# A change to a kernel

A Trainium2 kernel in Tile. Each change is traced through the code before it is run; then its result is given, and at the end why.

## The inputs

From the reference program:

~~~python
kernel_name = 'mk_seq_preln_d2_jaxref_r8_3889a9'
~~~

The reference program's inputs, by name, type and shape:

~~~text
L0_attn_x: float32 [4, 512, 256]
L0_attn_w_project: float32 [768, 256]
L0_attn_w_out: float32 [256, 256]
L0_ffn_router_w: float32 [2048, 256]
L0_ffn_router_b: float32 [2048]
L0_ffn_expert_w: float32 [8, 256, 256]
L0_ffn_expert_b: float32 [8, 256]
L1_attn_w_qkv: float32 [3072, 256]
L1_attn_w_proj: float32 [256, 2048]
L1_ffn_gate_W_packed: int32 [2048, 128]
L1_ffn_gate_scales: float32 [2048, 8]
L1_ffn_up_W_packed: int32 [2048, 128]
L1_ffn_up_scales: float32 [2048, 8]
L1_ffn_down_W_packed: int32 [256, 1024]
L1_ffn_down_scales: float32 [256, 64]
~~~

## The kernel

This version passes the check below. Parts that the changes do not touch are left out, as marked.

~~~python
from contextlib import ExitStack
import concourse.bass as bass
import concourse.tile as tile
from concourse import mybir
from concourse._compat import with_exitstack
from concourse.masks import make_identity
F32 = mybir.dt.float32
BF16 = mybir.dt.bfloat16
I32 = mybir.dt.int32
AF = mybir.ActivationFunctionType
ALU = mybir.AluOpType
AX = mybir.AxisListType
PSUM = bass.MemoryType.PSUM
P = 128
HID = 256
NS, NB = 4, 512
NT = 16
NC = 4
NBLK = 4
EPS = 1e-5
NEG = -1.0e30
NH0 = 16
NE = 8
NKV, HPK = 4, 4
SCALE1 = 1.0 / (128.0**0.5)
NJ = 8
# ... lines 27 to 45 left out
):
    nc = tc.nc
    const = ctx.enter_context(tc.tile_pool(name="const", bufs=1))
    xres = const.tile([P, NT, HID], F32, name="xres")
    def load_x(j):
        nc.sync.dma_start(
            out=xres[:, 4 * j : 4 * j + 4, :], in_=x[:, 4 * j : 4 * j + 4, :]
        )
# ... lines 54 to 57 left out
    in_order.enter_context(tc.manual_schedule(engines=order))
    ident = const.tile([P, P], F32, name="ident")
    make_identity(nc, ident)
    minus_half = const.tile([P, 4], F32, name="minus_half")
    nc.vector.memset(minus_half, -0.5)
    half_t = const.tile([P, 1], F32, name="half_t")
    nc.vector.memset(half_t, 0.5)
    minus_12 = const.tile([P, 1], F32, name="minus_12")
    nc.vector.memset(minus_12, -12.0)
    last_16 = const.tile([P, 1], F32, name="last_16")
    nc.vector.tensor_scalar(last_16, ident[:, P - 1 : P], 16.0, None, ALU.mult)
    mask32 = const.tile([P, 32], F32, name="mask32")
# ... lines 70 to 72 left out
    fold8 = const.tile([P, 8], F32, name="fold8")
# ... lines 74 to 76 left out
    mask8 = const.tile([P, NS, 8], F32, name="mask8")
    nc.vector.tensor_copy(mask8, fold8.unsqueeze(1).to_broadcast([P, NS, 8]))
    dn = ctx.enter_context(ExitStack())
    ps_dn = dn.enter_context(tc.tile_pool(name="dn", bufs=2, space=PSUM))
    w_ffn0 = ctx.enter_context(ExitStack())
    wa = w_ffn0.enter_context(tc.tile_pool(name="w_ffn0", bufs=1, side="right"))
    rw = wa.tile([P, 2, NE, HID], F32, name="rw")
    ew = wa.tile([P, 2, NE, HID], F32, name="ew")
    b1 = w_ffn0.enter_context(tc.tile_pool(name="f0_1", bufs=1, side="right"))
    b2 = w_ffn0.enter_context(tc.tile_pool(name="f0_2", bufs=2, side="right"))
    b5 = w_ffn0.enter_context(tc.tile_pool(name="f0_5", bufs=5, side="right"))
    slot = 0
    def need(engine, cost, gap=0, cond=None):
        return engine, cost, gap, cond
    class Stream:
        def __init__(self, gen):
            self.gen, self.last = gen, slot
            self.next = next(gen, None)
        def ready(self, left):
            if self.next is None:
                return False
            engine, cost, gap, cond = self.next
            return left[engine] > 0 and slot >= self.last + gap and (cond is None or cond())
        def go(self):
            engine, cost = self.next[:2]
            self.last = slot
            self.next = next(self.gen, None)
            return engine, cost
    streams = []
    deferred = []
    def defer(emit, slots=1):
        deferred.append((slot + slots, emit))
    left = {"PE": 0.0, "DVE": 0.0}
    def fill(**budget):
        nonlocal slot
        slot += 1
        for due in [d for d in deferred if d[0] <= slot]:
            deferred.remove(due)
            due[1]()
        for engine, b in budget.items():
            left[engine] = min(left[engine], 0.0) + b
        again = True
        while again:
            again = False
            for stream in list(streams):
                while stream.ready(left):
                    engine, cost = stream.go()
                    left[engine] -= cost
                    again = True
                if stream.next is None:
                    streams.remove(stream)
    normed = []
    def norm_pieces(j, pool, small, out, deinterleave=False, cond=None):
        yield need("DVE", 1.0, cond=lambda: not normed and (cond is None or cond()))
        normed.append(j)
        st = small.tile([P, 4, 6], F32, tag="ln_st", name=f"ln_st{j}")
        mv = small.tile([P, 4, 2], F32, tag="ln_mv", name=f"ln_mv{j}")
        rs = small.tile([P, 4], F32, tag="ln_rs", name=f"ln_rs{j}")
        for t in range(4):
            if t == 2:
                yield need("DVE", 1.0)
            nc.vector.bn_stats(st[:, t, :], xres[:, 4 * j + t, :])
            nc.vector.bn_aggr(mv[:, t, :], st[:, t, :])
        yield need("DVE", 0.2)
        v = small.tile([P, 4], F32, tag="rs_v", name=f"rs_v{j}")
        nc.vector.tensor_scalar(v, mv[:, :, 1], EPS, None, ALU.add)
        nc.gpsimd.tensor_tensor(rs, v, minus_half, ALU.pow)
        xn = pool.tile([P, 4, HID], F32, tag="xn", name=f"xn{j}")
        for t in range(4):
            if t % 2 == 0:
                yield need("DVE", 0.9, not t)
            src, dst = xres[:, 4 * j + t, :], xn[:, t, :]
            if deinterleave:
                src = src.rearrange("p (k two) -> p two k", two=2)
                dst = dst.rearrange("p (two k) -> p two k", two=2)
            nc.vector.tensor_scalar(
                dst, src, mv[:, t, 0:1], rs[:, t : t + 1], ALU.subtract, ALU.mult
            )
        out.append(xn)
    def layernorm(j, pool, small, deinterleave=False):
        out = []
        for _ in norm_pieces(j, pool, small, out, deinterleave):
            pass
        normed.clear()
        return out[0]
    def transposed(xn, hc, ps_pool, tag, name):
        ps = ps_pool.tile([P, 4, P], F32, tag=tag, name=name)
        for t in range(4):
            nc.tensor.transpose(ps[:, t, :], xn[:, t, hc * P : (hc + 1) * P], ident)
        return ps
    def normed_T(j, pool, small, ps_pool, tag, deinterleave=False, out_pool=None):
        xn = layernorm(j, pool, small, deinterleave)
        xT = (out_pool or pool).tile([P, 2, 512], F32, tag="xT", name=f"xT{j}")
        for hc in range(2):
            ps = transposed(xn, hc, ps_pool, tag, f"xT_ps{j}_{hc}")
            nc.scalar.copy(xT[:, hc, :], ps.rearrange("p t q -> p (t q)"))
        return xT
    def add_residual(g, ps):
        nc.vector.tensor_tensor(xres[:, g, :], xres[:, g, :], ps, ALU.add)
    xTs = {}
    def dense(ps, g, w, pair):
        xT = xTs[g // 4]
        for hc in range(2):
            nc.tensor.matmul(
                ps, lhsT=xT[:, hc, (g % 4) * P : (g % 4 + 1) * P],
                rhs=w[:, hc, 2 * pair : 2 * pair + 2, :].rearrange("p e o -> p (e o)"),
                start=hc == 0, stop=hc == 1,
            )
    loaded, folded = {}, set()
    def fold_pieces():
        for i, w in enumerate((rw, ew)):
            for c in range(4):
                yield need(
                    "DVE", 1.4, cond=lambda i=i, c=c: slot >= loaded.get((i, c), slot) + 3
                )
                ps = ps_dn.tile([P, 2, HID], F32, tag="dn", name=f"fold{i}_{c}")
                nc.tensor.matmul(
                    ps.rearrange("p e o -> p (e o)"), lhsT=sel[:, 4 * i + c, :], rhs=bp,
                    start=True, stop=True,
                )
                for hc in range(2):
                    to = w[:, hc, 2 * c : 2 * c + 2]
                    nc.vector.tensor_tensor(to, to, ps, ALU.add)
                folded.add((i, c))
    logits, weights, halves = {}, {}, {}
    products_left = 8 * NT
    def hidden_pieces(b):
        out = []
        done = (4 * b - 5, 1)
        last = b == NBLK - 1
        yield from norm_pieces(b, b1, b2, out, cond=lambda: b < 2 or done in halves)
        xT = b2.tile([P, 2, 512], F32, tag="xT", name=f"xT{b}")
        for hc in range(2):
            yield need("PE", 0.5, 0 if hc else 1 + last)
            ps = transposed(out[0], hc, ps_dn, "dn", f"xT_ps{b}_{hc}")
            ps = ps.rearrange("p t q -> p (t q)")
            if hc:
                nc.scalar.activation(xT[:, hc, :], ps, AF.Identity, bias=last_16)
            else:
                nc.scalar.copy(xT[:, hc, :], ps)
        normed.clear()
        xTs[b] = xT
    def logit_pieces():
        nonlocal products_left
        for g in range(NT):
            for pair in range(4):
                yield need(
                    "PE", 1.85,
                    cond=lambda g=g, pair=pair, at=(g - 0.9 + 0.22 * pair if g > 1 else 0.0):
                    g // 4 in xTs and (0, pair) in folded and (g < 2 or g - 2 in weights) and made() >= at,
                )
                if not pair:
                    lg = b2.tile([P, NE, HID], F32, tag="lg", name=f"lg{g}")
                ps = ps_dn.tile([P, 512], F32, tag="dn", name=f"lg_ps{g}_{pair}")
                dense(ps, g, rw, pair)
                products_left -= 1
                nc.scalar.copy(
                    lg[:, 2 * pair : 2 * pair + 2, :].rearrange("p e o -> p (e o)"), ps
                )
            logits[g] = lg, slot
    def result_pieces():
        nonlocal products_left
        for h in range(NT):
            for pair in range(4):
                yield need(
                    "PE", 1.85,
                    cond=lambda h=h, pair=pair: (1, pair) in folded
                    and h in weights and weights[h][1] < slot
                    and (pair < 2 or added.get((h, 0), slot) < slot)
                    and (pair or not h or added.get((h - 1, 1), slot) < slot)
                    and (made() >= h + 1 + 0.22 * pair or not logits),
                )
                c = weights[h][0]
                if pair % 2 == 0:
                    part = b1.tile([P, 4, HID], F32, tag="part", name=f"part{h}_{pair}")
                ps = ps_dn.tile([P, 2, HID], F32, tag="dn", name=f"eo{h}_{pair}")
                dense(ps.rearrange("p e o -> p (e o)"), h, ew, pair)
                products_left -= 1
# ... lines 255 to 260 left out
    def made():
        return steps_made / 17
    def counted(pieces):
        nonlocal steps_made
        for piece in pieces:
            yield piece
            steps_made += 1
    added = {}
    def addition_pieces():
        for g in range(NT):
            for half in range(2):
                yield need(
                    "DVE", 1.55,
                    cond=lambda k=(g, half): k in halves and halves[k][1] < slot,
                )
                part = halves[g, half][0]
# ... lines 277 to 281 left out
    def weight_pieces():
        tt, stt = nc.vector.tensor_tensor, nc.vector.scalar_tensor_tensor
        lessers = []
        for g in range(NT):
            yield need("DVE", 1.25, cond=lambda: g in logits and logits[g][1] < slot)
            d = logits[g][0]
            hi4 = b1.tile([P, 4, HID], F32, tag="hi4", name=f"hi4_{g}")
            lo4 = b1.tile([P, 4, HID], F32, tag="lo4", name=f"lo4_{g}")
            m2 = b1.tile([P, HID], F32, tag="m2", name=f"m2_{g}")
            gap = b1.tile([P, HID], F32, tag="gap", name=f"gap_{g}")
            th = b1.tile([P, HID], F32, tag="th", name=f"th_{g}")
            w1 = b1.tile([P, HID], F32, tag="w1", name=f"w1_{g}")
            c1 = b2.tile([P, NE], F32, tag="c1", name=f"c1_{g}")
            sums = b2.tile([P, NE + 1], F32, tag="sums", name=f"sums_{g}")
# ... lines 296 to 310 left out
            tt(gap, gap, m2, ALU.subtract)
            def lesser(th=th, gap=gap, w1=w1):
                nc.scalar.activation(th, gap, AF.Tanh, scale=0.5)
                nc.scalar.activation(w1, th, AF.Identity, bias=half_t, scale=0.5)
                lessers.append(th)
            defer(lesser, 2)
            for e in (0, 4):
                yield need("DVE", 1.25)
                tt(
                    d[:, e : e + 4], d[:, e : e + 4],
                    m2.unsqueeze(1).to_broadcast([P, 4, HID]), ALU.subtract,
                )
            yield need("DVE", 0.7, 1, cond=lambda: lessers)
            lessers.clear()
            owing = b5.tile([P, HID], F32, tag="owing", name=f"owing_{g}_")
            nc.vector.tensor_scalar(gap, gap, 0.0, -1.0, ALU.is_equal, ALU.mult)
            stt(owing, th, -1.0, gap, ALU.add, ALU.add)
            nc.vector.memset(sums[:, NE : NE + 1], 0.0)
            for e in range(NE):
                def sum_up(e=e, owing=owing, sums=sums, g=g):
                    spare = b2.tile([P, HID], BF16, tag="spare", name=f"spare_{g}_{e}")
                    nc.scalar.activation(
                        spare, owing, AF.Relu, scale=-1.0, accum_out=sums[:, e : e + 1]
                    )
                defer(sum_up)
                yield need("DVE", 0.95, cond=lambda: len(deferred) < 4)
                junk = b2.tile([P, HID], BF16, tag="junk", name=f"junk_{g}_{e}")
                stt(junk, d[:, e], 0.0, w1, ALU.is_gt, ALU.mult, accum_out=c1[:, e : e + 1])
                if e < NE - 1:
                    less = b5.tile([P, HID], F32, tag="owing", name=f"owing_{g}_{e}")
                    stt(less, d[:, e], 0.0, owing, ALU.is_equal, ALU.add)
                    owing = less
            yield need("DVE", 0.3, 1)
            tt(sums[:, :NE], sums[:, :NE], sums[:, 1:], ALU.subtract)
            stt(c1, sums[:, :NE], 0.5, c1, ALU.mult, ALU.add)
            weights[g] = c1, slot
            del logits[g]
    normed_first = []
    with ExitStack() as l0:
        w0 = l0.enter_context(tc.tile_pool(name="w_l0", bufs=1))
        a1 = l0.enter_context(tc.tile_pool(name="l0_1", bufs=1))
        a2 = l0.enter_context(tc.tile_pool(name="l0_2", bufs=2))
        a3 = l0.enter_context(tc.tile_pool(name="l0_3", bufs=3))
        ps_sc = l0.enter_context(tc.tile_pool(name="l0_sc", bufs=5, space=PSUM))
        ps_mm = l0.enter_context(tc.tile_pool(name="l0_mm", bufs=1, space=PSUM))
        wp = w0.tile([P, 2, 768], F32, name="wp")
        for hc in range(2):
            eng = nc.sync if hc else nc.scalar
            eng.dma_start(out=wp[:, hc, :], in_=w_project[hc * P : (hc + 1) * P, :])
        shift_row = mask32[:, 0:1]
        qk = w0.tile([P, 4, NBLK + 2, NS, P], F32, name="qk")
        maxes = [w0.tile([P, 4, 4, 32], F32, name=f"mx{i}") for i in range(2)]
        va = w0.tile([P, NBLK * NS * NH0 * 17 + 15], F32, name="va")
        per_block = NS * NH0 * 17
        wo = w0.tile([P, 2, HID], F32, name="wo")
        def blank(j, i):
            keys = qk[:, :, j].rearrange("p g s q -> p g (s q)")
            if i == 4:
                to = va.shape[1] if j == NBLK - 1 else (j + 1) * per_block
                nc.gpsimd.memset(va[:, j * per_block : to], 1.0)
                nc.gpsimd.memset(keys[96:97], 1.0)
            elif i:
                nc.gpsimd.memset(keys[32 * i - 32 : 32 * i - 31], 1.0)
            else:
                nc.gpsimd.memset(keys, 0.0)
        nc.vector.memset(va[:, :per_block], 1.0)
        nc.gpsimd.tensor_copy(
            qk[:, :, 0].rearrange("p g s q -> p g (s q)"),
            shift_row.unsqueeze(1).to_broadcast([P, 4, 512]),
        )
        nc.gpsimd.memset(qk[:, :, NBLK].rearrange("p g s q -> p g (s q)"), 0.0)
        ident_h = w0.tile([P, P], BF16, name="ident_h")
        nc.gpsimd.tensor_copy(ident_h, ident)
        later = w0.tile([P, P], BF16, name="later")
        nc.gpsimd.memset(later, 0.0)
        nc.gpsimd.affine_select(
            out=later, in_=later, compare_op=ALU.is_ge, fill=NEG,
            base=0, pattern=[[-1, P]], channel_multiplier=1,
        )
        bs = a3.tile([P, 2, 512], F32, tag="pt", name="bs")
        nc.sync.dma_start(out=bs[0:96], in_=bias)
        rows = b1.tile([P, 12, P], BF16, tag="part", name="rows")
        sel = rows[:, :8]
        bp = rows[:, 8:].rearrange("p i q -> p (i q)")
        def blanks(xn):
            after = b2.tile([P, 1], F32, tag="rs_v", name="after")
            nc.gpsimd.tensor_copy(after, xn[:, 3, 0:1])
            for i in range(2):
                nc.gpsimd.memset(maxes[i], 0.0)
# ... lines 400 to 403 left out
            br = a3.tile([P, 512], F32, tag="pt", name="br")[0:96]
            bh = a1.tile([P, 512], BF16, tag="oq", name="bh")[0:96]
# ... lines 406 to 417 left out
        def load_pair(w, dram, n):
            e, hc = divmod(n, 2)
            tc.keep_in_program_order(
                nc.sync.dma_start(
                    out=w[:, hc, 2 * e : 2 * e + 2],
                    in_=dram[hc * P : (hc + 1) * P, 2 * e : 2 * e + 2],
                )
            )
        def project(j, xT, half, stage, i):
            at = 256 * (1 - i) + 128 * half
            ps = ps_dn.tile([P, 512], F32, tag="dn", name=f"qk_ps{j}_{half}_{i}")
            for hc in range(2):
                nc.tensor.matmul(
                    ps, lhsT=wp[:, hc, at : at + P],
                    rhs=xT[:, hc].rearrange("p s q -> p (s q)"), start=hc == 0, stop=hc == 1,
                )
            nc.scalar.copy(stage[:, i], ps)
            if i:
                to = 4 + j % 2
                for r in range(8):
                    h = 32 * (r % 4)
                    eng = nc.scalar if j == 0 and r % 2 else nc.sync
                    eng.dma_start(
                        out=qk[h + 1 : h + 17, 2 * half + r // 4, j : to + 1 : to - j].rearrange(
                            "p i s q -> p i (s q)"
                        ),
                        in_=stage[16 * r : 16 * r + 16],
                    )
        def values(j, xT, s):
            ps = ps_dn.tile([P, 2, HID], F32, tag="dn", name=f"v_ps{j}_{s}")
            for i in range(2):
                for hc in range(2):
                    nc.tensor.matmul(
                        ps[:, i], lhsT=xT[:, hc, s + i], rhs=wp[:, hc, 512:768],
                        start=hc == 0, stop=hc == 1,
                    )
            at = j * per_block
            to = va[:, at : at + per_block].rearrange("p (s h d) -> p s h d", s=NS, d=17)
            nc.scalar.copy(
                to[:, s : s + 2, :, 0:16], ps.rearrange("p s (h d) -> p s h d", d=16)
            )
        def prepare(j):
            out = []
            yield from norm_pieces(j, b1, b2, out)
            if not j:
                blanks(out[0])
            xT = a1.tile([P, 2, NS, P], F32, tag="xT0", name=f"xT0_{j}")
            for hc in range(2):
                yield need("PE", 0.5, 1 - hc)
                ps = transposed(out[0], hc, ps_dn, "dn", f"x0_ps{j}_{hc}")
                nc.scalar.copy(
                    xT[:, hc].rearrange("p s (g b) -> p s g b", b=8),
                    ps.rearrange("p t q -> p (t q)").rearrange(
                        "p (g s b) -> p s g b", s=NS, b=8
                    ),
                )
            normed.clear()
            for half in range(2):
                if j or half:
                    stage = a1.tile([P, 2, 512], F32, tag="stage", name=f"stage{j}_{half}")
                else:
                    stage = b2.tile([P, NE, HID], F32, tag="lg", name="stage0")
                    stage = stage.rearrange("p e o -> p (e o)")[:, :1024].rearrange(
                        "p (i q) -> p i q", i=2
                    )
                for i in range(2):
                    yield need("PE", 1.75, 0 if half or i else 1)
                    project(j, xT, half, stage, i)
                if half == (not j):
                    for s in (0, 2):
                        yield need("PE", 1.75)
                        values(j, xT, s)
        AHEAD = 400
        batches = []
        for j in range(NBLK):
            n = (4, 2, 1, 1)[j]
            for s in range(NS):
                batches += [(j, s, range(g, g + n)) for g in range(0, 4, n)]
        NBT = len(batches)
        open_scores = {}
        def queries(j, g):
            return qk[:, g, 4 + j % 2]
        def greatest(n):
            j, s, gs = batches[n]
            nk = (j + 1) * P
            tiles = [ps_sc.tile([P, 512], F32, tag="sc", name=f"s1_{n}_{h}") for h in range(4)]
            for b, g in enumerate(gs):
                for h in range(4):
                    r = slice(32 * h, 32 * h + 32)
                    nc.tensor.matmul(
                        tiles[h][:, b * nk : (b + 1) * nk].rearrange("p (c k) -> p c k", k=P),
                        lhsT=queries(j, g)[r, s], rhs=qk[r, g, : j + 1, s, :],
                        start=b == 0, stop=False,
# ... lines 511 to 528 left out
        def shift(n):
            j, s, gs = batches[n]
            ps = ps_mm.tile([P, 4, P], F32, tag="mm", name=f"mxT_{n}")
            for b in range(len(gs)):
                nc.tensor.transpose(
                    ps[:, b], maxes[n % 2][:, b].rearrange("p h d -> p (h d)"), ident
                )
            g, nb = gs[0], len(gs)
            q = qk[:, g : g + nb, 4 + j % 2, s, :]
            nc.vector.tensor_tensor(q, q, ps[:, :nb], ALU.subtract)
        powers_of = {}
        def powers(n):
            j, s, gs = batches[n]
            nk, nb = (j + 1) * P, len(gs)
            tiles = [ps_sc.tile([P, 512], F32, tag="sc", name=f"s2_{n}_{h}") for h in range(4)]
# ... lines 544 to 551 left out
                            start=True, stop=True,
                        )
            powers_of[n] = []
            for pair in range(2):
                pt = a3.tile([P, 2, 512], F32, tag="pt", name=f"pt_{n}_{pair}")
                for i in range(2):
                    nc.scalar.activation(
                        pt[:, i, : nb * nk], tiles[2 * pair + i][:, : nb * nk], AF.Exp, scale=0.25
                    )
                last = pt[:, :, : nb * nk].rearrange("p h (b k) -> p h b k", b=nb)[
                    :, :, :, j * P :
                ]
                pattern = [[0, 2], [0, nb], [1, P]]
                if nb == 1:
                    last, pattern = last[:, :, 0], [[0, 2], [1, P]]
                nc.gpsimd.affine_select(
                    out=last, in_=last, compare_op=ALU.is_ge, fill=0.0,
                    base=0, pattern=pattern, channel_multiplier=-1,
                )
                powers_of[n].append(pt)
        avs_of = {}
        def mixed(n):
            j, s, gs = batches[n]
            nb = len(gs)
            av = ps_mm.tile([P, 4, P], F32, tag="mm", name=f"av_{n}")
            for b, g in enumerate(gs):
                for c in range(j + 1):
                    for r in range(4):
                        at = c * per_block + (s * NH0 + 4 * g + r) * 17
                        of = (b * (j + 1) + c) * P
                        nc.tensor.matmul(
                            av[32 * r : 32 * r + 32, b], lhsT=va[:, at : at + 32],
                            rhs=powers_of[n][r // 2][:, r % 2, of : of + P],
                            start=b == 0 and c == 0, stop=b == nb - 1 and c == j,
                        )
            del powers_of[n]
            if gs[0] == 0:
                avs_of[j, s] = a2.tile([P, 4, P], F32, tag="avs", name=f"avs_{j}_{s}")
            nc.scalar.copy(avs_of[j, s][:, gs[0] : gs[0] + nb], av[:, :nb])
        aTs = {}
        def divided(j, s):
            yield need("PE", 0.5, 1)
            avs = avs_of.pop((j, s))
            ps = ps_dn.tile([P, NH0, 32], F32, tag="dn", name=f"av_T{j}_{s}")
            for g in range(4):
                nc.tensor.transpose(
                    ps[:, 4 * g : 4 * g + 4].rearrange("p h d -> p (h d)"), avs[:, g], ident
                )
            rden = a2.tile([P, NH0], F32, tag="rden", name=f"rden_{j}_{s}")
            oq = a1.tile([P, NH0, 16], F32, tag="oq", name=f"oq_{j}_{s}")
            yield need("DVE", 0.7, 1)
            nc.vector.reciprocal(rden, ps[:, :, 16])
            nc.vector.tensor_tensor(
                oq, ps[:, :, 0:16], rden.unsqueeze(2).to_broadcast([P, NH0, 16]), ALU.mult
            )
            yield need("PE", 0.3, 1)
            if not s:
                aTs[j] = a1.tile([P, 2, 16, NS, 8], F32, tag="aT", name=f"aT{j}")
            ps = ps_dn.tile([P, 2, P], F32, tag="dn", name=f"oq_T{j}_{s}")
            for k in range(2):
                nc.tensor.transpose(
                    ps[:, k], oq[:, 8 * k : 8 * k + 8].rearrange("p h d -> p (h d)"), ident
                )
            nc.scalar.copy(aTs[j][:, :, :, s, :], ps.rearrange("p k (g b) -> p k g b", b=8))
            if s < NS - 1:
                return
            for t in (0, 2):
                yield need("PE", 1.75, 1)
                ps = ps_dn.tile([P, 2, HID], F32, tag="dn", name=f"o0_{j}_{t}")
                for i in range(2):
                    for k in range(2):
                        nc.tensor.matmul(
                            ps[:, i],
                            lhsT=aTs[j][:, k, 4 * (t + i) : 4 * (t + i) + 4].rearrange(
                                "p g s b -> p (g s b)"
                            ),
                            rhs=wo[:, k, :], start=k == 0, stop=k == 1,
                        )
                yield need("DVE", 0.7, 1)
                both = xres[:, 4 * j + t : 4 * j + t + 2, :]
                nc.vector.tensor_tensor(both, both, ps, ALU.add)
            fold_at = streams.index(fold) if fold in streams else len(streams) - 4
            streams.insert(fold_at, Stream(hidden_pieces(j)))
        ps = ps_mm.tile([P, 4, P], F32, tag="mm", name="idle")
        for i in range(3):
            nc.tensor.matmul(
                ps.rearrange("p b q -> p (b q)"), lhsT=ident, rhs=wp[:, 0, :512],
                start=not i, stop=i == 2,
            )
        load_x(1)
        for piece in prepare(0):
            pass
        nc.sync.dma_start(out=wo, in_=w_out.rearrange("(k p) o -> p k o", p=P))
        greatest(0)
        mask(0)
        fold = Stream(fold_pieces())
        streams += [
            fold, Stream(addition_pieces()), Stream(counted(weight_pieces())), Stream(result_pieces()),
            Stream(logit_pieces()),
        ]
        for n in range(NBT):
            j, s, gs = batches[n]
            if (not n or batches[n - 1][0] != j) and j + 1 < NBLK:
                inputs = Stream(prepare(j + 1))
                streams.insert(0, inputs)
            if n + 1 < NBT and batches[n + 1][0] != j:
                while inputs.next is not None:
                    fill(PE=2.0, DVE=2.0)
            with tc.high_priority(offset=AHEAD):
                if n + 1 < NBT:
                    greatest(n + 1)
                shift(n)
                if n + 1 < NBT:
                    mask(n + 1)
            fill(PE=(4.0, 2.0, 1.8, 1.6)[j], DVE=2.6)
            with tc.high_priority(offset=AHEAD):
                if n:
                    mixed(n - 1)
                powers(n)
            if n and batches[n - 1][2][-1] == 3:
                streams.insert(0, Stream(divided(*batches[n - 1][:2])))
            fill(PE=(4.0, 2.4, 2.2, 2.0)[j], DVE=2.6)
            if n < 8:
                w, dram = (rw, router_w) if n < 4 else (ew, expert_w)
                load_pair(w, dram, 2 * n % 8)
                load_pair(w, dram, 2 * n % 8 + 1)
                loaded[n // 4, n % 4] = slot
            if 1 <= n < 11:
                blank(2 + (n - 1) // 5, (n - 1) % 5)
            if n in (2, 6):
                load_x(n // 4 + 2)
        mixed(NBT - 1)
        streams.insert(0, Stream(norm_pieces(0, b1, b2, normed_first)))
        last = Stream(divided(*batches[NBT - 1][:2]))
        streams.insert(0, last)
        while last.next is not None:
            fill(PE=2.0, DVE=2.6)
    def dequant_pieces(pool, once, n, packed, scales, to, defer=defer):
        wi = pool.tile([P, 2, HID], I32, tag="dq_w", name=f"dq_w{n}")
        sc = pool.tile([P, 2, HID], F32, tag="dq_s", name=f"dq_s{n}")
        for i in range(2):
            nc.sync.dma_start(out=wi[:, i], in_=packed[i])
            for b in range(8):
                nc.sync.dma_start(out=sc[16 * b : 16 * b + 16, i], in_=scales[i](b))
        mi = once.tile([P, 2, 2, HID], I32, tag="dq_m", name=f"dq_m{n}")
        si = once.tile([P, 2, 2, HID], I32, tag="dq_i", name=f"dq_i{n}")
        a = once.tile([P, 2, 2, HID], F32, tag="dq_a", name=f"dq_a{n}")
        over = once.tile([P, 2, 2, HID], F32, tag="dq_b", name=f"dq_b{n}")
        sign = once.tile([P, 2, 2, HID], F32, tag="dq_c", name=f"dq_c{n}")
        ts, stt, tt = (
            nc.vector.tensor_scalar, nc.vector.scalar_tensor_tensor, nc.vector.tensor_tensor
        )
        yield need("DVE", 0.9)
        ts(mi[:, :, 0], wi, 7, None, ALU.bitwise_and)
        ts(mi[:, :, 1], wi, 4, 7, ALU.logical_shift_right, ALU.bitwise_and)
        defer(lambda: nc.scalar.activation(over, mi, AF.Relu, bias=minus_12, scale=2.0))
        yield need("DVE", 0.9)
        ts(si[:, :, 0], wi, 8, None, ALU.bitwise_and)
        ts(si[:, :, 1], wi, 4, 8, ALU.logical_shift_right, ALU.bitwise_and)
        defer(lambda: nc.scalar.activation(sign, si, AF.Identity, bias=half_t, scale=-0.125), 2)
        yield need("DVE", 1.25)
        stt(a, mi, 4.0, mi, ALU.max, ALU.add)
        yield need("DVE", 1.25, 1)
        stt(a, a, -4.0, over, ALU.add, ALU.add)
        yield need("DVE", 1.25, 1)
        tt(a, a, sign, ALU.mult)
        yield need("DVE", 1.3)
        tt(to, a, sc.unsqueeze(2).to_broadcast([P, 2, 2, HID]), ALU.mult)
    firsts = []
    def gate_up(ps, w, xT, jj, par):
        for half in range(2):
            nc.tensor.matmul(
                ps, lhsT=wgu[:, w, half, jj, par * P : (par + 1) * P], rhs=xT[:, half, :],
                start=half == 0, stop=half == 1,
            )
    with ExitStack() as l1:
        in_order.enter_context(tc.manual_schedule(engines={mybir.EngineType.Activation}))
        wb = l1.enter_context(tc.tile_pool(name="w_l1", bufs=1))
        wqkv = wb.tile([P, 2, NKV, HPK + 2, P], F32, name="wqkv")
        for kv, i in [(slice(None), slice(HPK + 1, HPK + 2))] + [
            (slice(kv, kv + 1), slice(0, HPK + 1)) for kv in range(NKV)
# ... lines 733 to 739 left out
        wpj = wb.tile([P, NKV * HPK, HID], F32, name="wpj")
        nc.sync.dma_start(out=wpj, in_=w_proj.rearrange("(e p) h -> p e h", p=P))
        c1 = l1.enter_context(tc.tile_pool(name="l1_1", bufs=1))
        c2 = l1.enter_context(tc.tile_pool(name="l1_2", bufs=2))
        ps_a = l1.enter_context(tc.tile_pool(name="l1_a", bufs=4, space=PSUM))
        ps_y = l1.enter_context(tc.tile_pool(name="l1_y", bufs=1, space=PSUM))
        seen = mask8.rearrange("p s b -> p (s b)").unsqueeze(1).to_broadcast([P, 16, 32])
        state = {}
        def into_T(out, to, name):
            for hc in range(2):
                yield need("PE", 0.5, 0 if hc else 2)
                ps = transposed(out[0], hc, ps_dn, "dn", f"{name}_ps{hc}")
                nc.scalar.copy(to[:, hc, :], ps.rearrange("p t q -> p (t q)"))
            normed.clear()
        def start_pieces(j):
            out = [] if j else normed_first
            if j:
                yield from norm_pieces(j, c1, c1, out, cond=lambda: (4 * j + 3, 1) in added)
            xT = c2.tile([P, 2, 512], F32, tag="xT", name=f"xT1_{j}")
            yield from into_T(out, xT, f"xT1_{j}")
            v = c2.tile([P, 4, NKV, P], F32, tag="v", name=f"v{j}")
            for t in range(4):
                yield need("PE", 1.75, 0 if t else 1)
                ps = ps_dn.tile([P, 512], F32, tag="dn", name=f"v1_ps{j}_{t}")
                for hc in range(2):
# ... lines 765 to 770 left out
        def project1(p, h):
            j, kv = divmod(p, NKV)
            xT = state[j][0]
            if not h:
                qT = c1.tile([P, HPK, 512], F32, tag="qT", name=f"qT{p}")
                kT = c1.tile([P, 512], F32, tag="kT", name=f"kT1_{p}")
                state["qk"] = qT, kT
            qT, kT = state["qk"]
            ps = ps_dn.tile([P, 512], F32, tag="dn", name=f"qk1_ps{p}_{h}")
            for hc in range(2):
# ... lines 781 to 783 left out
                )
            nc.scalar.copy(kT if h == HPK else qT[:, h, :], ps)
        def score(p):
            qT, kT = state.pop("qk")
            ps = ps_dn.tile([P, 4, HPK, 32], F32, tag="dn", name=f"s1_{p}")
            for t in range(4):
                for c in range(NC):
                    at = t * P + 32 * c
                    nc.tensor.matmul(
                        ps[32 * c : 32 * c + 32, t], lhsT=kT[:, at : at + 32],
                        rhs=qT[:, :, at : at + 32], start=True, stop=True,
                    )
            state["s"] = ps
        def softmax_1(p):
            ps = state.pop("s")
            sm = c1.tile([P, 16, 32], F32, tag="sm", name=f"sm{p}")
# ... lines 800 to 803 left out
            sc = c1.tile([P, 16, 4], F32, tag="sc", name=f"sc{p}")
# ... lines 805 to 808 left out
            mx = c1.tile([P, 16], F32, tag="mx", name=f"mx1_{p}")
            ex = c1.tile([P, 16, 4], F32, tag="ex", name=f"ex{p}")
# ... lines 811 to 815 left out
        def softmax_exp():
            ex, mx, sc = state["ex"]
            nc.scalar.activation(ex, sc, AF.Exp, scale=SCALE1)
        def softmax_2(p):
# ... lines 820 to 825 left out
            full = c1.tile([P, 16, NS, 8], F32, tag="full", name=f"full{p}")
# ... lines 827 to 831 left out
            pT = c1.tile([P, 4, HPK, 32], F32, tag="pT", name=f"pT{p}")
# ... lines 833 to 836 left out
        def mix(p):
            j, kv = divmod(p, NKV)
            v, pT = state[j][1], state.pop("p")
            avs = [
                ps_a.tile([P, 4, HPK, 32], F32, tag="a", name=f"a_{p}_{c}") for c in range(NC)
# ... lines 842 to 848 left out
            oT = c2.tile([P, HPK, 512], F32, tag="oT", name=f"oT{p}")
# ... lines 850 to 852 left out
        def mixed_out(n):
            for _ in range(n):
                state["a"].pop(0)()
        def output(p, t):
            j, kv = divmod(p, NKV)
            ys = state[j][2]
            if not kv and t % 2 == 0:
                ys.append(ps_y.tile([P, 2, HID], F32, tag=f"y{t // 2}", name=f"o1_{j}_{t}"))
            last = kv == NKV - 1
            for h in range(HPK):
                nc.tensor.matmul(
                    ys[t // 2][:, t % 2], lhsT=state["o"][:, h, t * P : (t + 1) * P],
                    rhs=wpj[:, HPK * kv + h, :],
                    start=kv == 0 and h == 0 and t % 2 == 0,
                    stop=last and h == HPK - 1 and t % 2 == 1,
                )
        def residuals(j):
            for i in range(2):
                both = xres[:, 4 * j + 2 * i : 4 * j + 2 * i + 2, :]
                nc.vector.tensor_tensor(both, both, state[j][2][i], ALU.add)
        def first_pieces(xT):
            out = []
            yield from norm_pieces(0, c1, c1, out, deinterleave=True)
            yield from into_T(out, xT, "xT2_0")
        def weight_in_pieces(dq, dq1):
            for q in range(NJ):
                yield from dequant_pieces(
                    dq, dq1, f"gu{q}",
                    [w[:, q].rearrange("p a k -> p (a k)") for w in (gate_w, up_w)],
                    [
                        lambda b, s=s: s[b : b + 1, q * 256 : (q + 1) * 256].to_broadcast([16, 256])
                        for s in (gate_s, up_s)
                    ],
                    wgu[:, :, :, q],
                )
        def first_products():
            for w in range(2):
                ps = ps_dn.tile([P, 512], F32, tag="dn", name=f"gu_first{w}")
                gate_up(ps, w, x_first, 0, 0)
                firsts.append(ps)
        NP = NBLK * NKV
        inputs = Stream(start_pieces(0))
        streams.insert(0, inputs)
        while inputs.next is not None:
            fill(PE=2.0, DVE=3.0)
        LAST = 2 * NKV
        share, freed = 0.0, False
        def between(dve=None):
            fill(PE=1.9 * share + 0.2, DVE=dve or 2.7 * share + 1.4)
        for p in range(-1, NP):
            j, kv = divmod(p, NKV)
            while p == LAST + 2 and (NT - 1, 1) not in added:
                fill(PE=2.0, DVE=3.0)
            if (NT - 1, 1) in added and not freed:
                freed = True
                w_ffn0.close()
                wc = ctx.enter_context(tc.tile_pool(name="w_ffn1", bufs=1, side="right"))
                wgu = wc.tile([P, 2, 2, NJ, 2 * P], F32, name="wgu")
                x_first = wc.tile([P, 2, 512], F32, name="x_first")
                dq = l1.enter_context(tc.tile_pool(name="l1_dq", bufs=2))
                dq1 = l1.enter_context(tc.tile_pool(name="l1_dq1", bufs=1))
                streams += [Stream(first_pieces(x_first)), Stream(weight_in_pieces(dq, dq1))]
            share = products_left / (9 * (LAST + 1 - p)) if p <= LAST else 0.0
            new = p + 1 < NP
            if p % NKV == 0 and j + 1 < NBLK:
                inputs = Stream(start_pieces(j + 1))
                streams.insert(0, inputs)
            if new and (p + 1) % NKV == 0:
                while inputs.next is not None:
                    fill(PE=2.0, DVE=3.0)
            for h in range(HPK + 1):
                if h == 2 and p >= 0:
                    mix(p)
                    mixed_out(2 if new else NC)
                    if not new:
                        first_products()
                if new:
                    project1(p + 1, h)
                    if h in (2, 3) and p >= 0:
                        mixed_out(1)
                    between()
            for t in range(4):
                if p >= 0:
                    output(p, t)
                if not t and new:
                    between()
                    score(p + 1)
                elif t == 1 and new:
                    softmax_1(p + 1)
                    between(1.2)
                    softmax_exp()
                elif t == 2 and new:
                    softmax_2(p + 1)
                    between()
                else:
                    between()
            if p >= 0 and kv == NKV - 1:
                residuals(j)
        while streams:
            fill(PE=2.0, DVE=3.0)
        in_order.close()
    with ExitStack() as f1:
        wd_p = f1.enter_context(tc.tile_pool(name="f1_w", bufs=1))
        d2 = f1.enter_context(tc.tile_pool(name="f1_2", bufs=2))
        d1 = f1.enter_context(tc.tile_pool(name="f1_1", bufs=1))
        d3 = f1.enter_context(tc.tile_pool(name="f1_3", bufs=3))
        ps_gu = f1.enter_context(tc.tile_pool(name="f1_gu", bufs=2, space=PSUM))
        ps_o = f1.enter_context(tc.tile_pool(name="f1_o", bufs=2, space=PSUM))
        wd = wd_p.tile([P, NJ, 2, HID], F32, name="wd")
        def inner(j):
            xT = normed_T(j, d2, d2, ps_dn, "dn", deinterleave=True) if j else x_first
            it = d2.tile([P, NJ, 2, 512], F32, tag="it", name=f"it{j}")
            for jj in range(NJ):
                for par in range(2):
                    n = f"{j}_{jj}_{par}"
                    if firsts:
                        gp, up = firsts
                        firsts.clear()
                    else:
                        gp = ps_gu.tile([P, 512], F32, tag="g", name=f"g_{n}")
                        up = ps_gu.tile([P, 512], F32, tag="u", name=f"u_{n}")
                        gate_up(gp, 0, xT, jj, par)
                        gate_up(up, 1, xT, jj, par)
                    sq = d3.tile([P, 512], F32, tag="sq", name=f"sq_{n}")
                    th = d3.tile([P, 512], F32, tag="th", name=f"th_{n}")
# ... lines 978 to 984 left out
                    )
                if j < 2 and jj % 4 == 3:
                    at = 4 * j + 2 * (jj // 4)
                    for _ in dequant_pieces(
# ... lines 989 to 994 left out
                    ):
                        pass
            return it
        def down(j, it):
            for t in range(4):
                ps = ps_o.tile([P, HID], F32, tag="o", name=f"y_{j}_{t}")
                for c in range(2 * NJ):
                    nc.tensor.matmul(
                        ps, lhsT=it[:, c // 2, c % 2, t * P : (t + 1) * P],
                        rhs=wd[:, c // 2, c % 2, :], start=c == 0, stop=c == 2 * NJ - 1,
                    )
                add_residual(4 * j + t, ps)
            nc.sync.dma_start(
                out=out[:, 4 * j : 4 * j + 4, :], in_=xres[:, 4 * j : 4 * j + 4, :]
            )
        pending = None
        for j in range(NBLK):
            it = inner(j)
            if pending is not None:
                down(*pending)
            pending = (j, it)
        down(*pending)
def kernel(**inputs):
# ... lines 1018 to 1021 left out
    def inner_units(m):
        m = m.reshape(*m.shape[:-1], NJ, P, 2)
        return np.swapaxes(m, -1, -2)
    def rows_thrice(*parts):
        m = np.zeros((96, len(parts), 512), np.float32)
        for i, part in enumerate(parts):
            for at in (0, 32, 64):
                m[at : at + 8, i] = np.concatenate(part)
        return m
    laid = {
        "x": a["L0_attn_x"].reshape(NS, NT, NC, 8, HID).transpose(2, 0, 3, 1, 4)
# ... lines 1033 to 1058 left out
    for name, m in laid.items():
        m = np.ascontiguousarray(m)
        arrays[f"in_{name}"] = m
        args.append(
            nc.dram_tensor(
# ... lines 1064 to 1066 left out
    args.append(nc.dram_tensor("out_0", (P, NT, HID), F32, kind="ExternalOutput").ap())
# ... lines 1068 to 1070 left out
    o = np.asarray(r.results[0]["out_0"]).reshape(NC, NS, 8, NT, HID)
    return np.ascontiguousarray(o.transpose(1, 3, 0, 2, 4)).reshape(NS, NB, HID)
~~~

## The check

Each version is built for the chip and then run in the instruction-level simulator with its race detector on. The run must end, and the outputs must be finite and agree with the reference within bounds. A version can fail by a data race, a semaphore race, a deadlock, NaN or inf, wrong values, a read of memory that it has not written, or a refusal by the build. The simulator fills memory that was never written with NaN and refuses most reads of bytes that still belong to an earlier tile. Tile gives a tile its slot at its first write; tiles of one tag take their slots in the order in which the code first writes them, while other ready work may be reordered; a deadlock over slots is found when the kernel is built.

## Change 1, to the kernel above

~~~diff
--- before.py
+++ after.py
@@ -126,6 +126,9 @@
                 if stream.next is None:
                     streams.remove(stream)
     normed = []
+    short = []
+    def bank_T(hc):
+        return short[0] if short and not hc else (ps_dn, "dn")
     def norm_pieces(j, pool, small, out, deinterleave=False, cond=None):
         yield need("DVE", 1.0, cond=lambda: not normed and (cond is None or cond()))
         normed.append(j)
@@ -208,7 +211,7 @@
         xT = b2.tile([P, 2, 512], F32, tag="xT", name=f"xT{b}")
         for hc in range(2):
             yield need("PE", 0.5, 0 if hc else 1 + last)
-            ps = transposed(out[0], hc, ps_dn, "dn", f"xT_ps{b}_{hc}")
+            ps = transposed(out[0], hc, *bank_T(hc), f"xT_ps{b}_{hc}")
             ps = ps.rearrange("p t q -> p (t q)")
             if hc:
                 nc.scalar.activation(xT[:, hc, :], ps, AF.Identity, bias=last_16)
@@ -351,8 +354,10 @@
         a1 = l0.enter_context(tc.tile_pool(name="l0_1", bufs=1))
         a2 = l0.enter_context(tc.tile_pool(name="l0_2", bufs=2))
         a3 = l0.enter_context(tc.tile_pool(name="l0_3", bufs=3))
-        ps_sc = l0.enter_context(tc.tile_pool(name="l0_sc", bufs=5, space=PSUM))
+        ps_sc = l0.enter_context(tc.tile_pool(name="l0_sc", bufs=4, space=PSUM))
         ps_mm = l0.enter_context(tc.tile_pool(name="l0_mm", bufs=1, space=PSUM))
+        ps_t = l0.enter_context(tc.tile_pool(name="l0_t", bufs=1, space=PSUM))
+        short.append((ps_t, "t"))
         wp = w0.tile([P, 2, 768], F32, name="wp")
         for hc in range(2):
             eng = nc.sync if hc else nc.scalar
@@ -464,7 +469,7 @@
             xT = a1.tile([P, 2, NS, P], F32, tag="xT0", name=f"xT0_{j}")
             for hc in range(2):
                 yield need("PE", 0.5, 1 - hc)
-                ps = transposed(out[0], hc, ps_dn, "dn", f"x0_ps{j}_{hc}")
+                ps = transposed(out[0], hc, *bank_T(hc), f"x0_ps{j}_{hc}")
                 nc.scalar.copy(
                     xT[:, hc].rearrange("p s (g b) -> p s g b", b=8),
                     ps.rearrange("p t q -> p (t q)").rearrange(
@@ -592,7 +597,7 @@
         def divided(j, s):
             yield need("PE", 0.5, 1)
             avs = avs_of.pop((j, s))
-            ps = ps_dn.tile([P, NH0, 32], F32, tag="dn", name=f"av_T{j}_{s}")
+            ps = ps_t.tile([P, NH0, 32], F32, tag="t", name=f"av_T{j}_{s}")
             for g in range(4):
                 nc.tensor.transpose(
                     ps[:, 4 * g : 4 * g + 4].rearrange("p h d -> p (h d)"), avs[:, g], ident
@@ -607,7 +612,7 @@
             yield need("PE", 0.3, 1)
             if not s:
                 aTs[j] = a1.tile([P, 2, 16, NS, 8], F32, tag="aT", name=f"aT{j}")
-            ps = ps_dn.tile([P, 2, P], F32, tag="dn", name=f"oq_T{j}_{s}")
+            ps = ps_t.tile([P, 2, P], F32, tag="t", name=f"oq_T{j}_{s}")
             for k in range(2):
                 nc.tensor.transpose(
                     ps[:, k], oq[:, 8 * k : 8 * k + 8].rearrange("p h d -> p (h d)"), ident
@@ -686,6 +691,7 @@
         streams.insert(0, last)
         while last.next is not None:
             fill(PE=2.0, DVE=2.6)
+        short.clear()
     def dequant_pieces(pool, once, n, packed, scales, to, defer=defer):
         wi = pool.tile([P, 2, HID], I32, tag="dq_w", name=f"dq_w{n}")
         sc = pool.tile([P, 2, HID], F32, tag="dq_s", name=f"dq_s{n}")
~~~

### Trace

1. The diff, hunk by hunk.
 - New list `short` and helper `bank_T(hc)`. It returns `short[0]` for hc 0 while the list is filled, else `(ps_dn, "dn")`.
 - `hidden_pieces`: transposes `xT_ps{b}_{hc}` take their PSUM tile from `bank_T(hc)`.
 - Pools of l0: `ps_sc` goes from 5 to 4 buffers. A new pool `ps_t` has bufs=1 and tag "t", and `short.append((ps_t, "t"))` is added.
 - `prepare`: `x0_ps{j}_{hc}` takes its tile from `bank_T(hc)`.
 - `divided`: `av_T{j}_{s}` moves from "dn" (2 buffers) to "t" (1 buffer).
 - `divided`: `oq_T{j}_{s}` moves likewise.
 - End of l0: `short.clear()`.

2. PSUM space. During l0 the pools hold dn 2, sc 4, mm 1 and t 1, which is 8 banks. The Trainium skill gives 8 banks of 2 KiB per partition. The largest tile in "t" is `[P, 4, P]` or `[P, NH0, 32]` in F32, 512 words, exactly one bank. `oq_T` is 256 words. It fits, and TensorE writes with VectorE or ScalarE reads of it are legal.

3. Use of `bank_T` outside l0. The last `divided` inserts `hidden_pieces(3)`, whose transposes may be emitted after l0 closes. `bank_T(hc)` is evaluated when each piece runs, and `short.clear()` stands inside the l0 block after its last `fill`. Later calls therefore fall back to "dn". The argument list `transposed(out[0], hc, *bank_T(hc), name)` matches `(xn, hc, ps_pool, tag, name)`. No name is used before it is bound.

4. Does `ps_sc` with 4 buffers block itself? Each of `greatest` and `powers` takes four tiles. In loop n the order is `greatest(n + 1)`, `shift(n)`, `mask(n + 1)`, then `powers(n)`. The tiles of `powers(n)` need those of `greatest(n + 1)` free, and their reader would be `mask(n + 1)`, emitted earlier; its body is left out, so that much is not settled. The tiles of `greatest(n + 2)` need those of `powers(n)` free, and these are read by the `AF.Exp` activations inside `powers(n)` itself. `shift` between them uses only "mm". Nothing printed makes a cycle here.

5. Does a single "t" slot suffice for `divided`? Its stages are as follows.
 - A, after `yield need("PE", 0.5, 1)`: transposes into `av_T` (tag "t").
 - B, after `yield need("DVE", 0.7, 1)`: `reciprocal(rden, ps[:, :, 16])`, then `tensor_tensor(oq, ps[:, :, 0:16], ...)`, the last reader of `av_T` and the first write of `oq`.
 - C, after `yield need("PE", 0.3, 1)`: transposes into `oq_T` (tag "t"), reading `oq`; then `nc.scalar.copy` frees `oq_T`.

 `oq` comes from `a1`, bufs=1, tag "oq". Within one call A, B, C is safe: B frees "t" before C takes it. The question is whether two calls overlap.

6. The slots by hand. `slot` starts at 0. `prepare(0)` is drained by a plain `for`, without `fill`. For j=0 the count is n=4, so batches 0 to 3 are `(0, s, range(0, 4))`, each ending in g=3.
 - n=0: fills make slots 1 and 2. `divided` is not inserted, since `if n and ...` fails.
 - n=1: the first fill is slot 3. `Stream(divided(0, 0))` is inserted at index 0 with `last`=3. The second fill is slot 4: 4 >= 3+1, so stage A emits `av_T0_0`, and `last`=4.
 - n=2: the extra `while inputs.next` does not run, because `batches[3][0]` is still 0. The first fill is slot 5: stage B emits the write of `oq_0_0`, and `last`=5. Then `Stream(divided(0, 1))` is inserted at index 0 with `last`=5. The second fill is slot 6.

7. Slot 6 in detail. `for stream in list(streams)` visits `divided(0, 1)` first: 6 >= 5+1, PE budget positive, so stage A emits `av_T0_1`. Its next piece wants DVE with gap 1, so it stops until slot 7. Then `divided(0, 0)` is visited: 6 >= 5+1, so stage C emits `oq_T0_0`.

 Could the budget prevent this? `left["PE"] = min(left, 0.0) + 4.0`. Overspend is at most one piece of 1.85, so at least 2.15 is there before the first stream. After 0.5 it is still positive, and stage C is ready. At slot 5 the DVE budget is likewise at least 2.6 minus one piece of at most 1.55, so stage B, at the front of the list, does run there.

 So the code writes `av_T0_1` before `oq_T0_0`, both in tag "t".

8. Following the slots.
 - `av_T0_1` takes the only "t" slot once `av_T0_0` (and any `x0_ps` or `xT_ps` tile before it) is released.
 - `oq_T0_0` comes later in the same tag, so it waits for `av_T0_1` to be released.
 - `av_T0_1` is released only after `tensor_tensor(oq, ...)` of (0, 1), which writes `oq_0_1`.
 - `oq_0_1` needs the single "oq" slot of `a1`, still held by `oq_0_0`.
 - `oq_0_0` is released only after its reader, the transposes into `oq_T0_0`.

 The last waits on the second: a closed cycle. Tiles of one tag are first written in code order, so no priority or reordering can put `oq_T0_0` ahead of `av_T0_1`. Before the change the same emission order was harmless: "dn" had two slots, so `oq_T0_0` could take the other one beside `av_T0_1`.

9. Remaining place: `x0_ps1_0` from `prepare(1)` also passes through "t". Its ScalarE copy writes `xT0`, so it adds a member to the queue without breaking the cycle. Left-out lines such as `mask` or `result_pieces` cannot loosen it: every wait in step 8 is printed.

10. Weighing. Space, names and operands are sound, and the "sc" pool shows no cycle in printed lines. The slot cycle between "t" and "oq" at the second `divided` call is met on every schedule, and slot deadlocks are found when the kernel is built, before any value is computed. The forecast is a deadlock.

Verdict before the run: it deadlocks (chance of passing: 4 in 100).

### Result

The version deadlocked.

~~~text
DeadlockException: Deadlock detected!
Tile oq_T0_0_648 (needed by I-649, InstMatmult from kernel.py::617) is waiting for a slot of tag 't' of pool 'l0_t' (bufs=1); all of that tag's slots are held by av_T0_1_640.
If the tiles on a line above must be live at the same time, raise bufs= for their tag or give some of them another tag.
  line 1074, in kernel: with tile.TileContext(nc) as tc:
~~~

## Trying a fix

Step 8 found it: oq_T0_0_648, written by I-649, waits for tag 't' (bufs=1), held by av_T0_1_640. `divided` needs exclusive use of "t" from `av_T` through `oq_T`; the transposes that use `bank_T(0)` must also stay outside that interval.

~~~diff
--- before.py
+++ after.py
@@ -128,4 +128,5 @@
     normed = []
     short = []
+    held = []
     def bank_T(hc):
         return short[0] if short and not hc else (ps_dn, "dn")
@@ -211,5 +212,5 @@
         xT = b2.tile([P, 2, 512], F32, tag="xT", name=f"xT{b}")
         for hc in range(2):
-            yield need("PE", 0.5, 0 if hc else 1 + last)
+            yield need("PE", 0.5, 0 if hc else 1 + last, lambda: hc or not held)
             ps = transposed(out[0], hc, *bank_T(hc), f"xT_ps{b}_{hc}")
             ps = ps.rearrange("p t q -> p (t q)")
@@ -469,5 +470,5 @@
             xT = a1.tile([P, 2, NS, P], F32, tag="xT0", name=f"xT0_{j}")
             for hc in range(2):
-                yield need("PE", 0.5, 1 - hc)
+                yield need("PE", 0.5, 1 - hc, lambda: hc or not held)
                 ps = transposed(out[0], hc, *bank_T(hc), f"x0_ps{j}_{hc}")
                 nc.scalar.copy(
@@ -596,5 +597,6 @@
         aTs = {}
         def divided(j, s):
-            yield need("PE", 0.5, 1)
+            yield need("PE", 0.5, 1, lambda: not held)
+            held.append((j, s))
             avs = avs_of.pop((j, s))
             ps = ps_t.tile([P, NH0, 32], F32, tag="t", name=f"av_T{j}_{s}")
@@ -619,4 +621,5 @@
                 )
             nc.scalar.copy(aTs[j][:, :, :, s, :], ps.rearrange("p k (g b) -> p k g b", b=8))
+            held.clear()
             if s < NS - 1:
                 return
~~~

At slot 6 `divided(0, 1)` is refused until `divided(0, 0)` has emitted `oq_T0_0` and its copy; the repeated pass can then admit it. Every wait for "t" thus points to earlier code, and PSUM stays at 8 banks. Some pieces may move by a slot. The left-out readers of the four "sc" buffers and a fault hidden behind this one remain the risks, but a pass is likely. Chance of passing: 82 in 100.

The patched version passed the check.

The pass confirms that the `held` gate, which fixes the order of the "t" tiles between calls, cures the fault; the patched version was not run on a chip. It gives up overlapping `divided` calls in "t". The cause's "must also stay outside that interval" is unproven: no run left out only the gates on the hc 0 transposes, and whether they are needed also turns on the engines in `order`, whose definition is not printed. A second "oq" buffer could break only the wait through "oq", untried.

## Why change 1 failed

The rule that decides it comes from the check's text: tiles of one tag are first written in code order, so no reordering lets an earlier call's tile pass a later call's tile that the code writes first in a one-slot tag. The code, not the message, supplies the wait back through "oq".

On a chip. The build stops while the instructions are being ordered, so no program exists and nothing reaches a chip.

The trace in hindsight. Steps 6 to 8 decided it, and the recount agrees: 2 + 4 + 1 + 1 is 8 banks; slots 3 to 6 follow from two `fill` calls per batch; the budgets at these slots are at least 4.0 - 1.85 = 2.15 and 2.6 - 1.55 = 1.05, both positive.

Step 4 rested partly on the left-out body of `mask`. The patched version keeps four "sc" buffers, the one-bank "t" pool and `bank_T` with its fallback to "dn", so its pass settles for this check the doubts over "sc", space and the calls of step 3.

Step 9 did not place `x0_ps1_0`: by the budgets it is emitted at slot 3, ahead of both `av_T` tiles, so it takes no part in the cycle. The trace named no second fault, and the run of the patched version showed none.

To carry over. When tiles of overlapping calls are moved into a tag with fewer slots, write out the interleaved first-write order of the calls, and check whether the release of the tiles that hold the slots depends, through another full tag or any other wait, on a tile that waits behind them.
